# A change to a kernel

A Trainium2 kernel in raw Bass. Each change is traced through the code before it is run; then its result is given, and at the end why.

## The inputs

From the reference program:

~~~python
kernel_name = 'mk_seq_preln_d1_jaxref_r4_e9ffb5'
~~~

The reference program's inputs, by name, type and shape:

~~~text
L0_attn_x: float32 [2, 2048, 256]
L0_attn_Wq: float32 [256, 256]
L0_attn_bq: float32 [256]
L0_attn_Wk: float32 [256, 256]
L0_attn_bk: float32 [256]
L0_attn_Wv: float32 [256, 256]
L0_attn_bv: float32 [256]
L0_attn_Wo: float32 [256, 256]
L0_attn_bo: float32 [256]
L0_attn_decay_params: float32 [16, 2]
L0_attn_mix_weights: float32 [16, 2]
L0_ffn_W1: float32 [1024, 256]
L0_ffn_b1: float32 [1024]
L0_ffn_W2: float32 [256, 1024]
L0_ffn_b2: float32 [256]
~~~

## The kernel

This version passes the check below. Parts that the changes do not touch are left out, as marked.

~~~python
from contextlib import ExitStack
import concourse.bass as bass
from concourse import mybir
F32 = mybir.dt.float32
F16 = mybir.dt.float16
ALU = mybir.AluOpType
ACT = mybir.ActivationFunctionType
AX = mybir.AxisListType
P = 128
BATCH, SEQ, EMBED = 2, 2048, 256
HEADS, HEAD_DIM, DECAYS = 16, 16, 2
FF = 4 * EMBED
EC = EMBED // P
FC = FF // P
BLOCKS = SEQ // P
PAIRS = HEADS // 2
STEPS = BATCH * PAIRS
GROUP = 512
TILES = GROUP // P
GROUPS = BATCH * SEQ // GROUP
HALF = SEQ // 2
LEVELS = (1024, 512, 256, 128)
RAW = len(LEVELS)
ROWS = DECAYS * HEAD_DIM
SIDES = 2 * HEADS
STACK = 3 * ROWS
MAXROWS = 2
SCALE = 32.0
W_SCALE = 64.0
MAXUNIT = 1024.0
LN_EPS = 1e-5
Q_EPS = 1e-5
QUADS = 16
def lead(ap, n):
    p, x = ap.shape
    return ap.unsqueeze(1).broadcast_to([p, n, x])
def normalize(nc, dve, x, out, stats, mv, rstd, spare, step, sqrt_in, sqrt_out, sqrt_count, last):
# ... lines 38 to 45 left out
    dve.wait_ge(sqrt_out, sqrt_count)
    step(nc.vector.reciprocal(rstd[:], rstd[:]))
    for t in range(TILES):
        ins = nc.vector.tensor_scalar(out[:, t], x[:, t], mv[:, t, 0:1], rstd[:, t:t + 1], ALU.subtract, ALU.mult)
    last(ins)
def spread_hat(eng, scr, first, last):
    row = scr["hat_row"][first:last]
    return eng.dma_start(scr["hat"][first:last].rearrange("h p x -> p h x"),
                         row.unsqueeze(0).broadcast_to([P, last - first, 2 * P]))
def for_groups(eng, body):
    with eng.Fori(0, GROUPS // 2 - 1) as i:
        for u in range(2):
            body(2 * i + u, u, 2)
    body(GROUPS - 2, 0, 1)
    body(GROUPS - 1, 1, 0)
class PairBuilder:
    CHUNKS = 2 * (RAW + 1)
    def __init__(self, nc, scr, sb, sem):
        self.nc, self.scr = nc, scr
        self.hi = sb("hi", [P, RAW + 1, SEQ], F16)
        self.lo = sb("lo", [P, RAW + 1, SEQ], F16)
        self.qk = sb("qk", [P, SEQ])
        self.table = sb("table_in", [P, 2 * HALF])
        self.decayed = sb("decayed", [P, 2, HALF])
        self.qk_in = sem("qk_in")
        self.decayed_ready, self.hi_ready, self.lo_ready = sem("decayed_ready"), sem("hi_ready"), sem("lo_ready")
    LOADS = 6
    def load(self, sp, pair):
        half = P // 2
        tables = self.scr["table"].rearrange("(k h s) n x -> k h s n x", k=2, s=2)
        for k, name in enumerate(("q", "k")):
            rows = self.scr[name].rearrange("b m (h r) t -> (b m h) r t", r=ROWS)[pair]
            sp.dma_start(self.qk[k * half:(k + 1) * half], rows.unsqueeze(1).broadcast_to([ROWS, DECAYS, SEQ])
                         ).then_inc(self.qk_in, QUADS)
# ... lines 80 to 85 left out
    def loaded(self, builds):
        return self.LOADS * QUADS * (builds + 1)
    def at(self, c):
        return (RAW if c < 2 else (c - 2) // 2), c % 2
    def half_view(self, t, level, side):
        if level == RAW:
            return t[:, side * HALF:(side + 1) * HALF].unsqueeze(1)
        hs = LEVELS[level]
        return t.rearrange("p (r s x) -> p r s x", s=2, x=hs)[:, :, side, :]
    def factors(self, level, side):
        hs = LEVELS[level]
        part = self.table[:, 2 * HALF - hs:2 * HALF] if side == 0 else self.table[:, 0:hs]
        return lead(part, HALF // hs)
    def source(self, c):
        level, side = self.at(c)
        if level == RAW:
            return self.half_view(self.qk[:], level, side)
        return self.decayed[:, c % 2].rearrange("p (r x) -> p r x", x=LEVELS[level])
    def w_rows(self):
        return self.qk[:], self.table[:]
    def w_turned(self):
        return (self.hi[:, 0].rearrange("p (c f) -> p c f", c=EC), self.hi[:, 1].rearrange("p (c e) -> p c e", c=FC))
    def w_turns(self):
        w1t, w2t = self.w_turned()
        return [w1t[:, q // 2, q % 2 * 512:(q % 2 + 1) * 512] for q in range(4)] + \
               [w2t[:, 2 * q:2 * q + 2].rearrange("p c e -> p (c e)") for q in range(4)]
    def ternary(self):
        return self.hi[:, 2], self.hi[:, 3]
    def sums_home(self):
        home = self.lo[:].rearrange("p l x -> p (l x)").bitcast(F32)
        size = 2 * EC * GROUP
        sums = [home[:, u * size:(u + 1) * size].rearrange("p (c r x) -> p c r x", c=EC, r=2) for u in range(2)]
        return sums, home[:, 2 * size:2 * size + EC * GROUP].rearrange("p (c x) -> p c x", c=EC)
    def below(self):
        return self.hi[:, 4]
    def multiply(self, ops, c):
        level, side = self.at(c)
        ops.tensor_tensor(self.source(c), self.half_view(self.qk[:], level, side),
                          self.factors(level, side), ALU.mult).then_inc(self.decayed_ready, 1)
    def cast(self, act, c, builds):
        level, side = self.at(c)
        if level < RAW:
            act.wait_ge(self.decayed_ready, (self.CHUNKS - 2) * builds + c - 1)
        self.nc.scalar.copy(self.half_view(self.hi[:, level], level, side), self.source(c)).then_inc(self.hi_ready, 1)
    def rest(self, eng, ops, c, builds):
        level, side = self.at(c)
        eng.wait_ge(self.hi_ready, self.CHUNKS * builds + c + 1)
        ops.tensor_tensor(self.half_view(self.lo[:, level], level, side), self.source(c),
                                     self.half_view(self.hi[:, level], level, side), ALU.subtract).then_inc(self.lo_ready, 1)
def token_block(nc, a, keep, builder, scr):
    ident, wot = keep["ident"], keep["wot"]
    with ExitStack() as ctx:
        def sb(name, shape, dt=F32):
            return ctx.enter_context(nc.sbuf_tensor(name, shape, dt))
        def sem(name):
            return ctx.enter_context(nc.semaphore(name))
        wn = sb("wn", [P, 4, EC, EMBED])
        wo_turned = sb("wo_turned", [P, EC, EMBED])
        w_hi = sb("w_hi", [P, 3, EC, EMBED], F16)
        w_lo = sb("w_lo", [P, 3, EC, EMBED], F16)
        bv_all = sb("bv_all", [P, EMBED])
        qbias = sb("qbias", [P, 2])
        kbias = sb("kbias", [P, 2])
# ... lines 149 to 157 left out
        hat = sb("hat", [HEADS, 2 * P])
        x = sb("x_tokens", [P, 2, TILES, EMBED])
        xt_hi = sb("xt_hi", [P, 2, EC, GROUP], F16)
        xt_lo = sb("xt_lo", [P, 2, EC, GROUP], F16)
# ... lines 162 to 168 left out
        turn = ctx.enter_context(nc.psum_tensor("turn", [P, EC, GROUP], F32))
        v_bank = ctx.enter_context(nc.psum_tensor("v_bank", [P, 2, 512], F32))
        qk_bank = ctx.enter_context(nc.psum_tensor("qk_bank", [P, 4, GROUP], F32))
# ... lines 172 to 187 left out
        DVE_STEPS = 3
        STORES = 1 + 2 + 2
        HALF_GROUPS = GROUPS // BATCH
# ... lines 191 to 193 left out
        def _(sp):
            def load_x(g, u):
                sp.dma_start(x[:, u], x_groups[g]).then_inc(x_loaded[u], QUADS)
            def store(b, at, kb, g, u, x_after=True):
                sp.wait_ge(v_taken, 2 * g + 4)
                sp.dma_start(scr["v"][b].rearrange("h p k c -> p h k c")[:, :, bass.ds(kb, TILES)],
                             v_out[:, u]).then_inc(stored[u], QUADS)
                if x_after:
# ... lines 202 to 205 left out
                for m in range(2):
                    sp.dma_start(scr["k"][b, m, :, bass.ds(at, GROUP)], k_out[:, u, m, :]).then_inc(stored[u], QUADS)
                for m in range(2):
                    sp.dma_start(scr["q"][b, m, :, bass.ds(at, GROUP)], q_out[:, u, m, :]).then_inc(stored[u], QUADS)
            load_x(0, 0)
            for m, name in ((2, "Wv"), (1, "Wk"), (0, "Wq"), (3, "Wo")):
# ... lines 212 to 221 left out
            sp.wait_ge(tables_out, 2 * QUADS)
            spread_hat(sp, scr, 0, 2).then_inc(hat_spread, QUADS)
            for u in range(2):
                sp.wait_ge(stored[u], (HALF_GROUPS // 2 + 1) * STORES * QUADS)
# ... lines 226 to 234 left out
        def _(pool):
            steps = [0]
            def then(ins):
                steps[0] += 1
                ins.then_inc(pool_step, 1)
                pool.wait_ge(pool_step, steps[0])
# ... lines 241 to 275 left out
            pool.wait_ge(power_ready, 2)
            pool.dma_start(scr["table"], power[:]).then_inc(tables_out, QUADS)
            sides = ((0, P - 1, 2 * HALF - P + 1), (P - 1, P, 0))
            nc.gpsimd.memset(hat[:, 2 * P - 1:2 * P], 0.0)
# ... lines 280 to 287 left out
            pool.wait_ge(hat_ready, 1)
            pool.dma_start(scr["hat_row"], hat[:]).then_inc(tables_out, QUADS)
        @block.vector
        def _(dve):
            steps = [0]
            def first(ins):
                steps[0] += 1
                ins.then_inc(dve_first, 1)
                dve.wait_ge(dve_first, steps[0])
            def x_hat_of(g, u):
                taken = [0]
                def step(ins):
                    taken[0] += 1
                    ins.then_inc(dve_step, 1)
                    dve.wait_ge(dve_step, DVE_STEPS * g + taken[0])
                dve.wait_ge(x_loaded[u], QUADS * (g // 2 + 1))
                normalize(nc, dve, x[:, u], x[:, u], stats, mv, rstd, spare, step, sqrt_in, sqrt_out, g + 1,
                          lambda ins: ins.then_inc(hat_done, 1))
            def x_t_of(g, u):
                dve.wait_ge(xt_act, g + 2)
                dve.wait_ge(qk_done, 4 * g + 4)
                nc.vector.tensor_tensor(xt_lo[:, u], turn[:], xt_hi[:, u], ALU.subtract).then_inc(xt_dve, 1)
# ... lines 310 to 320 left out
            first(nc.vector.tensor_reduce(mix_hm[:], mix_h[:], AX.X, ALU.add))
            first(nc.vector.reciprocal(mix_hm[:], mix_hm[:]))
            first(nc.vector.tensor_scalar(mix_h[:], mix_h[:], mix_hm[:, 0:1], None, ALU.mult))
            first(nc.vector.tensor_scalar(mix_hat[:], mix_h[0:HEADS], 0.5, None, ALU.mult))
# ... lines 325 to 333 left out
            def product(c):
                if c == 2:
                    dve.wait_ge(builder.qk_in, builder.loaded(0))
                if c >= 4:
                    dve.wait_ge(builder.lo_ready, c - 1)
                builder.multiply(nc.vector, c)
            def rest(c):
                builder.rest(dve, nc.vector, c, 0)
# ... lines 342 to 380 left out
        def _(act):
# ... lines 382 to 384 left out
            for name, tile in (("bq", q_bias_in), ("bk", k_bias_in)):
                act.dma_start(tile[:], a[name].rearrange("(c p) -> p c", p=P),
                              allow_slow_non_contiguous=True).then_inc(small_in, QUADS)
            act.dma_start(bv_all[:], bass.AP(a["bv"].tensor, 0, [[0, P], [1, EMBED]])).then_inc(small_in, QUADS)
            for name, tile in (("bo", keep["bo_all"]), ("b2", keep["b2_all"])):
                act.dma_start(tile[:], bass.AP(a[name].tensor, 0, [[0, P], [1, EMBED]])).then_inc(later_in, QUADS)
            act.dma_start(keep["b1_col"][:], a["b1"].rearrange("(c p) -> p c", p=P),
                          allow_slow_non_contiguous=True).then_inc(later_in, QUADS)
            def root(g):
                act.wait_ge(sqrt_in, g + 1)
                nc.scalar.activation(rstd[:], rstd[:], ACT.Sqrt).then_inc(sqrt_out, 1)
            def x_t_of(g, u):
                act.wait_ge(turned, g + 2)
                act.wait_ge(qk_done, 4 * g + 4)
                nc.scalar.copy(xt_hi[:, u], turn[:]).then_inc(xt_act, 1)
# ... lines 400 to 439 left out
        def _(pe):
            def turn_x(g, u):
                pe.wait_ge(hat_done, g + 1)
                pe.wait_ge(xt_dve, g + 1)
                pe.wait_ge(xt_act, g + 1)
                for c in range(EC):
                    for t in range(TILES):
                        last = nc.tensor.transpose(turn[:, c, t * P:(t + 1) * P], x[:, u, t, c * P:(c + 1) * P], ident[:])
                last.then_inc(turned, 1)
            def turn_w(m):
                for ec in range(EC):
                    for fc in range(EC):
                        src = wo_turned if m == 3 else wn[:, m]
                        last = nc.tensor.transpose(qk_bank[:, m, (ec * EC + fc) * P:(ec * EC + fc + 1) * P],
                                                   src[:, fc, ec * P:(ec + 1) * P], ident[:])
                last.then_inc(w_turned, 1)
# ... lines 456 to 460 left out
            for m in (2, 1, 0, 3):
                if m == 3:
                    pe.wait_ge(wo_ready, 2)
                turn_w(m)
            pe.wait_ge(w_taken, 4)
            pe.wait_ge(w_lo_ready, 3)
            def body(g, u, more):
                pe.wait_ge(xt_dve, g + 2)
                pe.wait_ge(xt_act, g + 2)
                pe.wait_ge(v_taken, 2 * g + 2)
                parts = [(c, x_part, w_part) for c in range(EC)
                         for x_part, w_part in ((xt_hi, w_hi), (xt_lo, w_hi), (xt_hi, w_lo))]
                for t in range(TILES):
                    for j, (c, x_part, w_part) in enumerate(parts):
                        last = nc.tensor.matmul(v_bank[:, t // 2, (t % 2) * EMBED:(t % 2 + 1) * EMBED],
                                                x_part[:, u, c, t * P:(t + 1) * P], w_part[:, 2, c],
                                                start=(j == 0), stop=(j == len(parts) - 1), skip_group_check=True)
                    if t % 2:
                        last.then_inc(v_done, 1)
                if more >= 1:
                    turn_x(g + 1, 1 - u)
                for k, (w, m) in enumerate(((1, 0), (1, 1), (0, 0), (0, 1))):
                    if k == 0:
                        pe.wait_ge(k_taken, 2 * g + 2)
                    if k == 2:
                        pe.wait_ge(q_taken, 2 * g + 2)
                    for j, (c, x_part, w_part) in enumerate(parts):
                        last = nc.tensor.matmul(qk_bank[:, k], w_part[:, w, c, m * P:(m + 1) * P], x_part[:, u, c],
                                                start=(j == 0), stop=(j == len(parts) - 1))
                    last.then_inc(qk_done, 1)
            for_groups(pe, body)
SLOTS = BLOCKS * 2
UNIT_SLOTS = BLOCKS // 2
UNITS = 4
LEAD = UNIT_SLOTS + 4
RING = 3
ITEMS = 4
RED_SLOT, TURN_SLOT = 4, 5
RING_STEP = ITEMS * SLOTS + UNITS
AHEAD_ITEMS = ITEMS * LEAD + 1
EXPS = 2 * SLOTS
W_TURNS = 8
TOTAL_BANK = RING - 1
INVERT_SLOTS = (9, 10)
ATTN_SLOT, TOTAL_SLOT, ROOT_SLOT, Z_SLOT, SPLIT_SLOT = 22, 23, 24, 26, 27
W_SLOT = SLOTS - 5
def for_steps(body):
    for i in range(STEPS):
        body(i, i, i + 1 < STEPS)
def ring_item(slot, k):
    turns = sum(1 for s in range(min(slot, 0), max(slot, 0)) if s % UNIT_SLOTS == TURN_SLOT and s >= 1 - UNIT_SLOTS)
    return ITEMS * slot + k + (turns if slot > 0 else -turns)
def turn_item(slot, more):
    return ring_item(slot, ITEMS) if more or slot < SLOTS - LEAD else ring_item(SLOTS - LEAD, 0)
def turn_taken(slot, more, o):
    return RING_STEP * o + turn_item(slot, more) + AHEAD_ITEMS + 1
def score_parts(block, side):
    at = block * P
    parts = []
    for level, hs in enumerate(LEVELS):
        mate = (at // hs) ^ 1
        for col in range(mate * hs, (mate + 1) * hs, min(hs, 512)):
            parts.append((level, col, min(hs, 512)))
    parts.append((RAW, at, P))
    return [p for p in parts if side is None or p[1] // HALF == side]
def attention_and_ffn_block(nc, a, keep, builder, scr, out):
    ident, wot = keep["ident"], keep["wot"]
    w1t, w2t = builder.w_turned()
    PART = HEADS * GROUP // P
    with ExitStack() as ctx:
        def sb(name, shape, dt=F32):
            return ctx.enter_context(nc.sbuf_tensor(name, shape, dt))
        def sem(name):
            return ctx.enter_context(nc.semaphore(name))
        q_stack = [sb(f"q_stack{h}", [STACK + MAXROWS, 2, RAW + 1, HALF], F16) for h in range(2)]
        k_stack = [sb(f"k_stack{h}", [STACK + MAXROWS, RAW + 1, SEQ], F16) for h in range(2)]
        probs = sb("probs", [P, 4, HALF])
        diag = [sb(f"diag{h}", [P, BLOCKS, P]) for h in range(2)]
        mask = [sb(f"mask{h}", [P, P]) for h in range(2)]
        v_ones = [sb(f"v_ones{h}", [P, BLOCKS, ROWS]) for h in range(2)]
        part_max = sb("part_max", [P, 2, UNIT_SLOTS, 5])
        row_max = sb("row_max", [P, 2, UNIT_SLOTS])
        max_repeated = sb("max_repeated", [P, MAXROWS * RAW, UNIT_SLOTS])
        max_rows = sb("max_rows", [MAXROWS * RAW * UNIT_SLOTS, P], F16)
        unit = sb("unit", [P, 1])
        warm = sb("warm", [P, 1])
        ones = sb("ones", [P, P])
        abs_sum = sb("abs_sum", [P, 2])
        cut = sb("cut", [P, 2])
        neg_cut = sb("neg_cut", [P, 2])
        heads_out = sb("heads_out", [P, 2, 512])
        tile = [ctx.enter_context(nc.psum_tensor(f"tile{t}", [P, 2, 512], F32)) for t in range(2)]
        ring = ctx.enter_context(nc.psum_tensor("ring", [P, RING + 1, 512], F32))
        acc = ring[:, RING]
        sums_in, early_inv = builder.sums_home()
        heads = [sums_in[u][:, :, 0] for u in range(2)]
        inv_all = [early_inv, sb("inv_next", [P, EC, GROUP])[:]]
        x_in = diag[0][:].rearrange("p b x -> p (b x)").rearrange("p (u t e) -> p u t e", u=2, t=TILES)
        y = builder.decayed[:].rearrange("p u (t e) -> p u t e", t=TILES)
        z = sb("z", [P, TILES, EMBED])
        z_hi = sb("z_hi", [P, EC, GROUP], F16)
        z_lo = sb("z_lo", [P, EC, GROUP], F16)
        hidden = probs[:].rearrange("p b (f x) -> p (b f) x", x=GROUP)
        h_hi = diag[1][:].rearrange("p b x -> p (b x)").bitcast(F16).rearrange("p (f x) -> p f x", f=FC)
        h_lo = builder.qk[:].bitcast(F16).rearrange("p (f x) -> p f x", f=FC)
        result = builder.table[:].rearrange("p (u t e) -> p u t e", u=2, t=TILES)
        p_sums_in = sb("p_sums_in", [P, 2, 2, PART])
        p_sums = sb("p_sums", [P, PART])
        inv = sb("inv", [P, PART])
        stats = sb("stats2", [P, TILES, 6])
        mv = sb("mv2", [P, TILES, 2])
        rstd = sb("rstd2", [P, TILES])
        b2_part = sb("b2_part", [P, 2, EMBED], F16)
        b2_rest = sb("b2_rest", [P, EMBED])
        b2_rows = sb("b2_rows", [P, EMBED], F16)
        pick = sb("pick", [P, P], F16)
        attn = ring[:, 0:2].rearrange("p b (t e) -> p (b t) e", e=EMBED)
        turn = ring[:, 0:2]
        down = ring[:, 2:4].rearrange("p b (t e) -> p (b t) e", e=EMBED)
        def up(f):
            return tile[f // 2 % 2][:, f % 2]
        tile_full = sem("tile_full")
        exp_done = sem("exp_done")
        probs_used = sem("probs_used")
        ring_full = sem("ring_full")
        ring_free = sem("ring_free")
        acc_full, acc_free = sem("acc_full"), sem("acc_free")
        out_stored = [sem(f"out_stored{h}") for h in range(2)]
        blocks_seen = sem("blocks_seen")
        max_ready, max_seen = sem("max_ready"), sem("max_seen")
        repeated_ready = sem("repeated_ready")
        rows_in = sem("rows_in")
        diag_ready = sem("diag_ready")
        stack_free = [sem(f"stack_free{h}") for h in range(2)]
        raw_in = [sem(f"raw_in{h}") for h in range(2)]
        k_in = [[sem(f"k_in{h}_{x}") for x in range(2)] for h in range(2)]
        q_in = [[[sem(f"q_in{h}_{half}_{x}") for x in range(2)] for half in range(2)] for h in range(2)]
        mask_in = [sem(f"mask_in{h}") for h in range(2)]
        v_in = [sem(f"v_in{h}") for h in range(2)]
        qk_in, lo_ready = builder.qk_in, builder.lo_ready
        unit_ready, const_ready = sem("unit_ready"), sem("const_ready")
        hat_in = sem("hat_in")
        ffn_w_in, sums_ready = sem("ffn_w_in"), sem("sums_ready")
        total_ready, cuts_ready = sem("total_ready"), sem("cuts_ready")
        below_ready, ternary_ready = sem("below_ready"), sem("ternary_ready")
        w_turned, w_taken = sem("ffn_w_turned"), sem("ffn_w_taken")
        LO_ROWS = RAW * UNIT_SLOTS
        CHUNKS = builder.CHUNKS
        PART_DMAS = 3
        w_rows = builder.w_rows()
        ternary, below = builder.ternary(), builder.below()
        w_turns = builder.w_turns()
        def turn_bank(q):
            return ring[:, (TOTAL_BANK + q) % RING]
        sums_loaded = [sem(f"sums_loaded{u}") for u in range(2)]
        x_loaded = [sem(f"x_loaded2_{u}") for u in range(2)]
        stored = [sem(f"out_done{u}") for u in range(2)]
        sums_added, heads_ready, x_bias_ready = sem("sums_added"), sem("heads_ready"), sem("x_bias_ready")
        attn_done, y_ready, stats_ready, mv_ready = sem("attn_done"), sem("y_ready"), sem("stats_ready"), sem("mv_ready")
        sqrt_in, sqrt_out, rstd_ready = sem("sqrt_in2"), sem("sqrt_out2"), sem("rstd_ready")
        z_ready, turned = sem("z_ready"), sem("turned2")
        z_hi_ready, z_lo_ready = sem("z_hi_ready"), sem("z_lo_ready")
        up_done, up_taken, h_lo_ready = sem("up_done"), sem("up_taken"), sem("h_lo_ready")
        down_done, result_ready = sem("down_done"), sem("result_ready")
        p_sums_loaded = [sem(f"p_sums_loaded{u}") for u in range(2)]
        p_sums_added, inv_ready, inv_stored = sem("p_sums_added"), sem("inv_ready"), sem("inv_stored")
        inv_in = [sem(f"inv_in{u}") for u in range(2)]
        b2_step, b2_ready = sem("b2_step"), sem("b2_ready")
        LAG = 2
        x_groups = a["x"].rearrange("b s e -> (b s) e").rearrange("(g t p) e -> g p t e", t=TILES, p=P)
        out_groups = out.rearrange("b s e -> (b s) e").rearrange("(g t p) e -> g p t e", t=TILES, p=P)
        out_scr = scr["out"].rearrange("b f (c h) (r q k d) t -> k b f q c r d h t", c=EC, r=2, q=2, k=2)[0]
        p_scr = scr["out"].rearrange("b f h (r q k d) t -> k d b f q r h t", r=2, q=2, k=2)[1, 0]
        FIRST_HALF = QUADS * (1 + 2 * PAIRS)
        ALL_STEPS = QUADS * (1 + 2 * STEPS)
        def place(g):
            return g // 4, g // 2 % 2, g % 2
        block = ctx.enter_context(nc.Block())
        masks = bass.AP(scr["hat"].tensor, P - 1, [[4 * P * P, PAIRS], [2 * P * P, 2], [2 * P - 1, P], [1, P]])
        order = [("rest", 0), ("rest", 1), ("product", 2)]
        for c in range(3, CHUNKS):
            order += [("product", c), ("rest", c - 1)]
        order.append(("rest", CHUNKS - 1))
        pool_steps = (order[:5], order[5:14], order[14:], [])
        hi_slot = (0, 1, 3, 4, 6, 8, 9, 11, 13, 15)
        @block.sync
        def _(sp):
            def load_part(h, k, done, level, count, first, columns):
                row = (2 * k + h) * ROWS
                hi, lo = builder.hi, builder.lo
                for j, part in enumerate((hi, lo, hi) if k else (hi, hi, lo)):
                    src = part[row:row + ROWS, level:level + count, first:first + columns]
                    if k:
                        dst = k_stack[h][j * ROWS:(j + 1) * ROWS, level:level + count, first:first + columns]
                    elif columns == HALF:
                        dst = q_stack[h][j * ROWS:(j + 1) * ROWS, first // HALF, level:level + count, :]
                    else:
                        dst = q_stack[h][j * ROWS:(j + 1) * ROWS, :, level]
                    sp.dma_start(dst, src).then_inc(done, QUADS)
            def load_raw(h, builds):
                sp.wait_ge(lo_ready, CHUNKS * (builds - 1) + 2)
                for k in range(2):
                    load_part(h, k, raw_in[h], RAW, 1, 0, SEQ)
            def load_q(h, half, x):
                load_part(h, 0, q_in[h][half][x], 2 * x, 2, half * HALF, HALF)
            def load_k(h, x):
                load_part(h, 1, k_in[h][x], 2 * x, 2, 0, SEQ)
            def load_v(h, pair):
                sp.dma_start(v_ones[h][:], scr["v"].rearrange("b (h s) p k c -> (b h) s p k c", s=2)[pair, h]
                             ).then_inc(v_in[h], QUADS)
            def load_mask(h, pair):
                if pair >= 1:
                    sp.wait_ge(hat_in, QUADS)
                sp.dma_start(mask[h][:], masks[pair % PAIRS, h]
                             ).then_inc(mask_in[h], QUADS)
            def store_max_rows(h, half, taken):
                sp.wait_ge(ring_free, taken)
                sp.dma_start(q_stack[h][STACK:STACK + MAXROWS, half, 0:RAW],
                             max_rows[:]).then_inc(rows_in, QUADS)
            def store_out(i, u):
                sp.wait_ge(acc_free, UNITS * i + u + 2)
                h, half = u // 2, u % 2
                row = (i // PAIRS) * HEADS + i * 2 + (half * HEADS + h)
                sp.dma_start(scr["out"].rearrange("b f h r t -> (b f h) r t")[row], heads_out[:, u % 2]
                             ).then_inc(out_stored[u % 2], QUADS)
            def load_p_sums(g):
                u = g % 2
                if g >= 2:
                    sp.wait_ge(inv_ready, g - 1)
                for r in range(2):
                    sp.dma_start(p_sums_in[:, u, r], p_scr[place(g)][r].rearrange("h (j x) -> h j x", x=PART)
                                 ).then_inc(p_sums_loaded[u], QUADS)
            def load_sums(g):
                u = g % 2
                if g >= 2:
                    sp.wait_ge(attn_done, g - 1)
                for c in range(EC):
                    for r in range(2):
                        sp.dma_start(sums_in[u][:, c, r], out_scr[place(g)][c, r]).then_inc(sums_loaded[u], QUADS)
            def load_x(g):
                u = g % 2
                if g >= 2:
                    sp.wait_ge(y_ready, g - 1)
                sp.dma_start(x_in[:, u], x_groups[g]).then_inc(x_loaded[u], QUADS)
            def store_inverse(g):
                sp.wait_ge(inv_ready, g + 1)
                sp.dma_start(scr["inv"][g], inv[:]).then_inc(inv_stored, QUADS)
            def spread_inverse(g):
                u = g % 2
                if g >= 2:
                    sp.wait_ge(heads_ready, g - 1)
                sp.wait_ge(inv_stored, (g + 1) * QUADS)
                rows = scr["inv"][g].rearrange("(c h j) x -> c h (j x)", c=EC, h=HEADS // EC)
                for c in range(EC):
                    sp.dma_start(inv_all[u][:, c], rows[c].unsqueeze(0).broadcast_to([HEAD_DIM, HEADS // EC, GROUP])
                                 ).then_inc(inv_in[u], QUADS)
            def store_result(g):
                sp.wait_ge(result_ready, g + 1)
                sp.dma_start(out_groups[g], result[:, g % 2]).then_inc(stored[g % 2], QUADS)
            for x in range(2):
                load_k(0, x)
                load_q(0, 0, x)
            load_mask(0, 0)
            load_raw(0, 1)
            load_mask(1, 0)
            for x in range(2):
                load_q(0, 1, x)
            load_v(0, 0)
            load_raw(1, 1)
            for x in range(2):
                load_q(1, 0, x)
            builder.load(sp, 1)
            store_max_rows(0, 0, turn_taken(TURN_SLOT - UNIT_SLOTS, True, 0))
            def step(i, o, more):
                sp.wait_ge(stack_free[1], i + 1)
                for x in range(2):
                    load_k(1, x)
                    load_q(1, 1, x)
                sp.wait_ge(acc_free, UNITS * i + 1)
                load_v(1, i)
                if o > 0:
                    store_out(i - 1, UNITS - 1)
                store_max_rows(0, 1, turn_taken(TURN_SLOT, more, o))
                if o == 0:
                    spread_hat(sp, scr, 2, HEADS).then_inc(hat_in, QUADS)
                if o == STEPS - 1:
                    for h in range(2):
                        sp.wait_ge(out_stored[h], FIRST_HALF)
                    load_p_sums(0)
                    load_p_sums(1)
                    sp.wait_ge(lo_ready, CHUNKS * STEPS)
                    for m, (name, chunks) in enumerate((("W1", FC), ("W2", EC))):
                        sp.dma_start(w_rows[m].rearrange("p (c e) -> p c e", c=chunks),
                                     a[name].rearrange("(c p) e -> p c e", p=P)).then_inc(ffn_w_in, QUADS)
                    for h in range(2):
                        sp.wait_ge(raw_in[h], 2 * PART_DMAS * QUADS * STEPS)
                        for done in (*q_in[h][0], *q_in[h][1], *k_in[h]):
                            sp.wait_ge(done, PART_DMAS * QUADS * STEPS)
                    load_sums(0)
                    load_sums(1)
                if more:
                    sp.wait_ge(blocks_seen, SLOTS * i + BLOCKS + 1)
                    load_mask(0, i + 1)
                    load_raw(0, i + 2)
                store_out(i, 0)
                if o == STEPS - 1:
                    for g in range(2):
                        store_inverse(g)
                    for g in range(2):
                        spread_inverse(g)
                if more:
                    sp.wait_ge(lo_ready, CHUNKS * (i + 1) + 6)
                    load_q(0, 0, 0)
                store_max_rows(1, 0, turn_taken(UNIT_SLOTS + TURN_SLOT, more, o))
                if more:
                    sp.wait_ge(stack_free[0], i + 1)
                    load_k(0, 0)
                    sp.wait_ge(lo_ready, CHUNKS * (i + 2))
                    load_q(0, 0, 1)
                    load_k(0, 1)
                    for x in range(2):
                        load_q(0, 1, x)
                store_out(i, 1)
                if more:
                    load_v(0, i + 1)
                if o == STEPS - 1:
                    load_x(0)
                    load_x(1)
                store_max_rows(1, 1, turn_taken(2 * UNIT_SLOTS + TURN_SLOT, more, o))
                if o == STEPS - 1:
                    load_p_sums(2)
                    load_p_sums(3)
                if i + 2 < STEPS:
                    builder.load(sp, i + 2)
                if more:
                    sp.wait_ge(blocks_seen, SLOTS * i + 2 * BLOCKS + 1)
                    load_mask(1, i + 1)
                    load_raw(1, i + 2)
                store_out(i, 2)
                if more:
                    for x in range(2):
                        load_q(1, 0, x)
                    store_max_rows(0, 0, turn_taken(3 * UNIT_SLOTS + TURN_SLOT, more, o))
                if o == STEPS - 1:
                    load_x(2)
                    store_inverse(2)
                    spread_inverse(2)
                    store_out(i, UNITS - 1)
            for_steps(step)
            load_sums(2)
            for g in range(GROUPS):
                if g >= 1:
                    store_result(g - 1)
                if g == 0:
                    for h in range(2):
                        sp.wait_ge(out_stored[h], ALL_STEPS)
                if g + 4 < GROUPS:
                    load_p_sums(g + 4)
                if g + 3 < GROUPS:
                    store_inverse(g + 3)
                    spread_inverse(g + 3)
                    load_sums(g + 3)
                    load_x(g + 3)
                if g == 1:
                    for h in range(2):
                        sp.wait_ge(mask_in[h], QUADS * STEPS)
                        sp.wait_ge(v_in[h], QUADS * STEPS)
                    sp.wait_ge(qk_in, builder.loaded(STEPS - 1))
                    sp.wait_ge(rows_in, QUADS * UNITS * STEPS)
            store_result(GROUPS - 1)
            for u in range(2):
                sp.wait_ge(stored[u], GROUPS // 2 * QUADS)
        @block.gpsimd
        def _(pool):
            def free(c, builds):
                if c == 2:
                    pool.wait_ge(qk_in, builder.loaded(builds))
                pool.wait_ge(lo_ready, CHUNKS * builds + max(c - 1, 2))
            def diag_minus_max(h, half, count):
                pool.wait_ge(max_ready, count)
                part = diag[h][:, half * UNIT_SLOTS:(half + 1) * UNIT_SLOTS]
                nc.gpsimd.tensor_tensor(part, part, row_max[:, half].unsqueeze(2).broadcast_to([P, UNIT_SLOTS, P]),
                                        ALU.subtract).then_inc(diag_ready, 1)
            def add_out_bias(g):
                pool.wait_ge(x_loaded[g % 2], QUADS * (g // 2 + 1))
                nc.gpsimd.tensor_tensor(x_in[:, g % 2], x_in[:, g % 2], lead(keep["bo_all"][:], TILES), ALU.add
                                        ).then_inc(x_bias_ready, 1)
            def divide(g):
                u = g % 2
                pool.wait_ge(sums_loaded[u], 2 * EC * QUADS * (g // 2 + 1))
                nc.gpsimd.tensor_tensor(heads[u], sums_in[u][:, :, 0], sums_in[u][:, :, 1], ALU.add
                                        ).then_inc(sums_added, 1)
                pool.wait_ge(inv_in[u], EC * QUADS * (g // 2 + 1))
                pool.wait_ge(sums_added, g + 1)
                nc.gpsimd.tensor_tensor(heads[u], heads[u], inv_all[u], ALU.mult).then_inc(heads_ready, 1)
            def split_out_bias():
                steps = [0]
                def then(ins):
                    steps[0] += 1
                    ins.then_inc(b2_step, 1)
                    pool.wait_ge(b2_step, steps[0])
# ... lines 862 to 864 left out
                then(nc.gpsimd.tensor_copy(b2_part[:, 0], b2_all[:]))
                then(nc.gpsimd.tensor_tensor(b2_rest[:], b2_all[:], b2_part[:, 0], ALU.subtract))
                then(nc.gpsimd.tensor_copy(b2_part[:, 1], b2_rest[:]))
                for part in range(3):
                    then(nc.gpsimd.memset(pick[part * 32:part * 32 + 1], 1.0))
                then(nc.gpsimd.tensor_copy(b2_rows[0:1], b2_part[0:1, 0]))
                then(nc.gpsimd.tensor_copy(b2_rows[32:33], b2_part[32:33, 1]))
                nc.gpsimd.tensor_tensor(b2_rows[64:65], b2_rest[64:65], b2_part[64:65, 1], ALU.subtract
                                        ).then_inc(b2_ready, 1)
                pool.wait_ge(b2_ready, 1)
# ... lines 875 to 894 left out
        def _(act):
            def cast(c, builds):
                if c == 0:
                    act.wait_ge(qk_in, builder.loaded(builds))
                    for h in range(2):
                        act.wait_ge(raw_in[h], 2 * PART_DMAS * QUADS * builds)
                level, side = builder.at(c)
                if side == 0 and level in (0, 2):
                    for h in range(2):
                        for done in (q_in[h][0][level // 2], q_in[h][1][level // 2], k_in[h][level // 2]):
                            act.wait_ge(done, PART_DMAS * QUADS * builds)
                builder.cast(act, c, builds)
            def root(g):
                act.wait_ge(sqrt_in, g + 1)
                nc.scalar.activation(rstd[:], rstd[:], ACT.Sqrt).then_inc(sqrt_out, 1)
            def split_z(g):
                act.wait_ge(turned, g + 1)
                nc.scalar.copy(z_hi[:], turn[:]).then_inc(z_hi_ready, 1)
            def relu(g, f):
                bias = keep["b1_col"][:, f:f + 1]
                act.wait_ge(up_done, FC * g + f + 1)
                nc.scalar.activation(h_hi[:, f], up(f), ACT.Relu, bias=bias)
                nc.scalar.activation(hidden[:, f], up(f), ACT.Relu, bias=bias).then_inc(up_taken, 1)
# ... lines 918 to 925 left out
            def repeat_max(par, count):
                act.wait_ge(max_ready, count)
                nc.scalar.copy(max_repeated[:], row_max[:, par].unsqueeze(1).broadcast_to([P, MAXROWS * RAW, UNIT_SLOTS])
                               ).then_inc(repeated_ready, 1)
# ... lines 930 to 932 left out
            def step(i, o, more):
                def take_unit(u):
                    act.wait_ge(acc_full, UNITS * i + u + 1)
                    act.wait_ge(out_stored[u % 2], QUADS * (2 * i + u // 2 + 1))
                    nc.scalar.copy(heads_out[:, u % 2], acc[:]).then_inc(acc_free, 1)
                for s in range(SLOTS):
# ... lines 939 to 948 left out
                    for c in range(CHUNKS):
                        if more and hi_slot[c] == s:
                            cast(c, i + 1)
                    if not more and s == ROOT_SLOT:
                        root(0)
                    if not more and s == SPLIT_SLOT:
                        split_z(0)
                if o == STEPS - 1:
# ... lines 957 to 960 left out
                    relu(g, f)
                    if f == 3 and g + 1 < GROUPS:
                        root(g + 1)
                if g + 1 < GROUPS:
                    split_z(g + 1)
        @block.vector
        def _(dve):
            def ring_bank(n):
                return ring[:, n % RING]
            def max_block(slot, b, i, o=0):
                h, q = b // BLOCKS % 2, b % BLOCKS
                out = part_max[:, b // UNIT_SLOTS % 2, b % UNIT_SLOTS]
                for k in range(ITEMS):
                    n = ring_item(slot, k)
                    if q == 0 and k == ITEMS - 1:
                        dve.wait_ge(mask_in[h], QUADS * (i + 1 + b // SLOTS))
                    dve.wait_ge(ring_full, RING_STEP * o + n + AHEAD_ITEMS + 1)
                    if k < ITEMS - 1:
                        nc.vector.tensor_reduce(out[:, k:k + 1], ring_bank(n), AX.X, ALU.max).then_inc(ring_free, 1)
                        continue
                    nc.vector.tensor_reduce(out[:, 3:4], ring_bank(n)[:, 0:3 * P], AX.X,
                                            ALU.max).then_inc(blocks_seen, 1)
                    nc.vector.tensor_tensor_reduce(out=diag[h][:, q], in0=ring_bank(n)[:, 3 * P:4 * P], in1=mask[h][:],
                                                   scale=1.0, scalar=-3.0e38, op0=ALU.mult, op1=ALU.max,
                                                   accum_out=out[:, 4:5]).then_inc(ring_free, 1)
            def finish_max(par, seen, count):
                dve.wait_ge(blocks_seen, seen)
                if count is not None:
                    dve.wait_ge(diag_ready, count)
                nc.vector.tensor_reduce(row_max[:, par], part_max[:, par], AX.X, ALU.max).then_inc(max_ready, 1)
            def split_max(slot, unit_count, more=True, o=0):
                n = turn_item(slot, more)
                dve.wait_ge(ring_full, RING_STEP * o + n + AHEAD_ITEMS + 1)
                if unit_count is not None:
                    dve.wait_ge(rows_in, QUADS * unit_count)
                src = ring_bank(n)[0:MAXROWS * LO_ROWS, 0:P]
                nc.vector.tensor_scalar(max_rows[:], src, -1.0 / MAXUNIT, None, ALU.mult).then_inc(max_seen, 1)
                dve.wait_ge(max_seen, (unit_count if unit_count is not None else 0) + 1)
                nc.vector.scalar_tensor_tensor(out=max_rows[LO_ROWS:], in0=src[LO_ROWS:], scalar=-1.0 / MAXUNIT,
                                               in1=max_rows[LO_ROWS:], op0=ALU.mult,
                                               op1=ALU.subtract).then_inc(ring_free, 1)
            def invert(g):
                u = g % 2
                dve.wait_ge(p_sums_loaded[u], 2 * QUADS * (g // 2 + 1))
                if g >= 1:
                    dve.wait_ge(inv_stored, QUADS * g)
                nc.vector.tensor_tensor(p_sums[:], p_sums_in[:, u, 0], p_sums_in[:, u, 1], ALU.add).then_inc(p_sums_added, 1)
                dve.wait_ge(p_sums_added, g + 1)
                nc.vector.reciprocal(inv[:], p_sums[:]).then_inc(inv_ready, 1)
            def divide(g):
                u = g % 2
                dve.wait_ge(sums_loaded[u], 2 * EC * QUADS * (g // 2 + 1))
                nc.vector.tensor_tensor(heads[u], sums_in[u][:, :, 0], sums_in[u][:, :, 1], ALU.add
                                        ).then_inc(sums_added, 1)
                dve.wait_ge(inv_in[u], EC * QUADS * (g // 2 + 1))
                dve.wait_ge(sums_added, g + 1)
                nc.vector.tensor_tensor(heads[u], heads[u], inv_all[u], ALU.mult).then_inc(heads_ready, 1)
            def residual(g):
                dve.wait_ge(attn_done, g + 1)
                dve.wait_ge(x_bias_ready, g + 1)
                if g >= 2:
                    dve.wait_ge(result_ready, g - 1)
                nc.vector.tensor_tensor(y[:, g % 2], attn, x_in[:, g % 2], ALU.add).then_inc(y_ready, 1)
                dve.wait_ge(y_ready, g + 1)
                for t in range(TILES):
                    ins = nc.vector.bn_stats(stats[:, t], y[:, g % 2, t])
                ins.then_inc(stats_ready, 1)
            def variance(g):
                dve.wait_ge(stats_ready, g + 1)
                for t in range(TILES):
                    ins = nc.vector.bn_aggr(mv[:, t], stats[:, t])
                ins.then_inc(mv_ready, 1)
                dve.wait_ge(mv_ready, g + 1)
                nc.vector.tensor_scalar(rstd[:], mv[:, :, 1], LN_EPS, None, ALU.add).then_inc(sqrt_in, 1)
            def normal(g):
                dve.wait_ge(sqrt_out, g + 1)
                nc.vector.reciprocal(rstd[:], rstd[:]).then_inc(rstd_ready, 1)
                dve.wait_ge(rstd_ready, g + 1)
                if g >= 1:
                    dve.wait_ge(turned, g)
                for t in range(TILES):
                    ins = nc.vector.tensor_scalar(z[:, t], y[:, g % 2, t], mv[:, t, 0:1], rstd[:, t:t + 1],
                                                  ALU.subtract, ALU.mult)
                ins.then_inc(z_ready, 1)
            def rest_z(g):
                dve.wait_ge(z_hi_ready, g + 1)
                nc.vector.tensor_tensor(z_lo[:], turn, z_hi[:], ALU.subtract).then_inc(z_lo_ready, 1)
            def rest_h(g, f):
                dve.wait_ge(up_taken, FC * g + f + 1)
                nc.vector.tensor_tensor(h_lo[:, f], hidden[:, f], h_hi[:, f], ALU.subtract).then_inc(h_lo_ready, 1)
            def add_down(g):
                u = g % 2
                dve.wait_ge(down_done, g + 1)
                if g >= 2:
                    dve.wait_ge(stored[u], QUADS * (g // 2))
                nc.vector.tensor_tensor(result[:, u], down, y[:, u], ALU.add).then_inc(result_ready, 1)
            def sum_weight(m):
                dve.wait_ge(ffn_w_in, 2 * QUADS)
                nc.vector.tensor_reduce(abs_sum[:, m:m + 1], w_rows[m], AX.X, ALU.add,
                                        apply_absolute_value=True).then_inc(sums_ready, 1)
            def cut_weights():
                dve.wait_ge(total_ready, 1)
                nc.vector.tensor_scalar(cut[:], ring[:, TOTAL_BANK, 0:2], 1.0 / (FF * EMBED), Q_EPS, ALU.mult, ALU.add
                                        ).then_inc(cuts_ready, 1)
                dve.wait_ge(cuts_ready, 1)
                nc.vector.tensor_scalar(neg_cut[:], cut[:], -0.5, None, ALU.mult)
                nc.vector.tensor_scalar(cut[:], cut[:], 0.5, None, ALU.mult).then_inc(cuts_ready, 1)
            def mark_below(m):
                dve.wait_ge(cuts_ready, 2)
                if m == 1:
                    dve.wait_ge(ternary_ready, 1)
                nc.vector.tensor_scalar(below, w_rows[m], neg_cut[:, m:m + 1], None, ALU.is_lt).then_inc(below_ready, 1)
            def make_ternary(m):
                dve.wait_ge(below_ready, m + 1)
                nc.vector.scalar_tensor_tensor(out=ternary[m], in0=w_rows[m], scalar=cut[:, m:m + 1], in1=below,
                                               op0=ALU.is_gt, op1=ALU.subtract).then_inc(ternary_ready, 1)
            def take_turn(q):
                dve.wait_ge(w_turned, q + 1)
                nc.vector.tensor_copy(w_turns[q], turn_bank(q)).then_inc(w_taken, 1)
# ... lines 1080 to 1145 left out
        def _(pe):
# ... lines 1147 to 1171 left out
            def turn_max(slot, count, more=True, o=0):
                n = turn_item(slot, more)
                pe.wait_ge(ring_free, RING_STEP * o + n + AHEAD_ITEMS - RING + 1)
                pe.wait_ge(repeated_ready, count)
                nc.tensor.transpose(ring[0:MAXROWS * LO_ROWS, n % RING, 0:P],
                                    max_repeated[:].rearrange("p r b -> p (r b)"), ident[:]).then_inc(ring_full, 1)
# ... lines 1178 to 1223 left out
            def turn_z(g):
                pe.wait_ge(z_ready, g + 1)
                for c in range(EC):
                    for t in range(TILES):
                        last = nc.tensor.transpose(turn[:, c, t * P:(t + 1) * P], z[:, t, c * P:(c + 1) * P], ident[:])
                last.then_inc(turned, 1)
# ... lines 1230 to 1243 left out
            def down_bias(g):
                if g == 0:
                    pe.wait_ge(b2_ready, 1)
                    pe.wait_ge(w_taken, W_TURNS)
                    pe.wait_ge(acc_free, UNITS * STEPS + 1)
                else:
                    pe.wait_ge(result_ready, g)
                for t in range(TILES):
                    nc.tensor.matmul(down[:, t], pick[:], b2_rows[:], start=(t % 2 == 0), stop=False,
                                     skip_group_check=True)
            def down_product(g, f):
                pe.wait_ge(h_lo_ready, FC * g + f + 1)
                for part in (h_hi, h_lo):
                    for t in range(TILES):
                        last = nc.tensor.matmul(down[:, t], part[:, f, t * P:(t + 1) * P], w2t[:, f], start=False,
                                                stop=(f == FC - 1 and part is h_lo), skip_group_check=True)
                if f == FC - 1:
                    last.then_inc(down_done, 1)
            def total_weights():
                pe.wait_ge(sums_ready, 2)
                nc.tensor.matmul(ring[:, TOTAL_BANK, 0:2], ones[:], abs_sum[:], start=True, stop=True).then_inc(total_ready, 1)
# ... lines 1265 to 1288 left out
            def step(i, o, more):
                for s in range(SLOTS):
# ... lines 1291 to 1314 left out
                    if s % UNIT_SLOTS == TURN_SLOT and (more or s + UNIT_SLOTS < SLOTS):
                        turn_max(s, UNITS * i + s // UNIT_SLOTS + 2, more, o)
                    if not more and s == ATTN_SLOT:
                        attn_product(0)
                    if not more and s == TOTAL_SLOT:
                        total_weights()
                    if not more and s == Z_SLOT:
                        turn_z(0)
                    if not more and s >= W_SLOT and s < W_SLOT + W_TURNS // 2:
# ... lines 1324 to 1340 left out
INPUTS = {"x": "L0_attn_x", "Wq": "L0_attn_Wq", "bq": "L0_attn_bq", "Wk": "L0_attn_Wk", "bk": "L0_attn_bk",
# ... lines 1342 to 1344 left out
def build(nc, a, out):
    scr = {
        "inv": nc.dram_tensor("inv_scratch", [GROUPS, P, HEADS * GROUP // P], F32).ap(),
        "q": nc.dram_tensor("q_scratch", [BATCH, 2, P, SEQ], F32).ap(),
        "k": nc.dram_tensor("k_scratch", [BATCH, 2, P, SEQ], F32).ap(),
        "v": nc.dram_tensor("v_scratch", [BATCH, HEADS, P, BLOCKS, ROWS], F32).ap(),
        "table": nc.dram_tensor("table_scratch", [SIDES, DECAYS, 2 * HALF], F32).ap(),
        "hat_row": nc.dram_tensor("hat_row_scratch", [HEADS, 2 * P], F32).ap(),
        "hat": nc.dram_tensor("hat_scratch", [HEADS, P, 2 * P], F32).ap(),
        "out": nc.dram_tensor("out_scratch", [BATCH, 2, HEADS, P, GROUP], F32).ap(),
    }
    with ExitStack() as ctx:
        def sb(name, shape, dt=F32):
            return ctx.enter_context(nc.sbuf_tensor(name, shape, dt))
        keep = {"ident": sb("ident", [P, P]), "ident16": sb("ident16", [P, P], F16),
                "wot": sb("wot", [P, EC, EMBED]), "bo_all": sb("bo_all", [P, EMBED]), "b2_all": sb("b2_all", [P, EMBED]),
                "b1_col": sb("b1_col", [P, FC])}
        with ExitStack() as scores:
            builder = PairBuilder(nc, scr, lambda name, shape, dt=F32: scores.enter_context(nc.sbuf_tensor(name, shape, dt)),
                                  lambda name: scores.enter_context(nc.semaphore(name)))
            token_block(nc, a, keep, builder, scr)
            attention_and_ffn_block(nc, a, keep, builder, scr, out)
def kernel(**inputs):
    import numpy as np
# ... lines 1369 to 1372 left out
    for short, name in INPUTS.items():
        array = np.ascontiguousarray(inputs[name])
        arrays[f"in_{short}"] = array
        a[short] = nc.dram_tensor(f"in_{short}", array.shape, mybir.dt.from_np(array.dtype), kind="ExternalInput").ap()
    out = nc.dram_tensor("out", (BATCH, SEQ, EMBED), F32, kind="ExternalOutput").ap()
# ... lines 1378 to 1381 left out
~~~

## The check

Each version is built for the chip and then run in the instruction-level simulator with its race detector on. The run must end, and the outputs must be finite and agree with the reference within bounds. A version can fail by a data race, a semaphore race, a deadlock, NaN or inf, wrong values, a read of memory that it has not written, or a refusal by the build. The simulator fills memory that was never written with NaN and refuses most reads of bytes that still belong to an earlier tile.

## Change 1, to the kernel above

~~~diff
--- before.py
+++ after.py
@@ -502,7 +502,7 @@
 W_TURNS = 8
 TOTAL_BANK = RING - 1
 INVERT_SLOTS = (9, 10)
-ATTN_SLOT, TOTAL_SLOT, ROOT_SLOT, Z_SLOT, SPLIT_SLOT = 22, 23, 24, 26, 27
+ATTN_SLOT, TOTAL_SLOT, ROOT_SLOT, Z_SLOT, SPLIT_SLOT = 22, 23, 24, 25, 26
 W_SLOT = SLOTS - 5
 def for_steps(body):
     for i in range(STEPS):
@@ -566,7 +566,7 @@
         result = builder.table[:].rearrange("p (u t e) -> p u t e", u=2, t=TILES)
         p_sums_in = sb("p_sums_in", [P, 2, 2, PART])
         p_sums = sb("p_sums", [P, PART])
-        inv = sb("inv", [P, PART])
+        inv = sb("inv", [P, 2, PART])
         stats = sb("stats2", [P, TILES, 6])
         mv = sb("mv2", [P, TILES, 2])
         rstd = sb("rstd2", [P, TILES])
@@ -704,7 +704,7 @@
                 sp.dma_start(x_in[:, u], x_groups[g]).then_inc(x_loaded[u], QUADS)
             def store_inverse(g):
                 sp.wait_ge(inv_ready, g + 1)
-                sp.dma_start(scr["inv"][g], inv[:]).then_inc(inv_stored, QUADS)
+                sp.dma_start(scr["inv"][g], inv[:, g % 2]).then_inc(inv_stored, QUADS)
             def spread_inverse(g):
                 u = g % 2
                 if g >= 2:
@@ -802,12 +802,12 @@
                         load_q(1, 0, x)
                     store_max_rows(0, 0, turn_taken(3 * UNIT_SLOTS + TURN_SLOT, more, o))
                 if o == STEPS - 1:
+                    load_sums(2)
                     load_x(2)
                     store_inverse(2)
                     spread_inverse(2)
                     store_out(i, UNITS - 1)
             for_steps(step)
-            load_sums(2)
             for g in range(GROUPS):
                 if g >= 1:
                     store_result(g - 1)
@@ -1002,11 +1002,11 @@
             def invert(g):
                 u = g % 2
                 dve.wait_ge(p_sums_loaded[u], 2 * QUADS * (g // 2 + 1))
-                if g >= 1:
-                    dve.wait_ge(inv_stored, QUADS * g)
+                if g >= 2:
+                    dve.wait_ge(inv_stored, QUADS * (g - 1))
                 nc.vector.tensor_tensor(p_sums[:], p_sums_in[:, u, 0], p_sums_in[:, u, 1], ALU.add).then_inc(p_sums_added, 1)
                 dve.wait_ge(p_sums_added, g + 1)
-                nc.vector.reciprocal(inv[:], p_sums[:]).then_inc(inv_ready, 1)
+                nc.vector.reciprocal(inv[:, u], p_sums[:]).then_inc(inv_ready, 1)
             def divide(g):
                 u = g % 2
                 dve.wait_ge(sums_loaded[u], 2 * EC * QUADS * (g // 2 + 1))
~~~

### Trace

1. The hunks, in order.
- `Z_SLOT` goes 26 to 25 and `SPLIT_SLOT` 27 to 26. This moves `turn_z(0)` on the tensor queue (PSUM `ring[:, 0:2]`, semaphores `z_ready`, `turned`) and `split_z(0)` on the scalar queue (`z_hi_ready`).
- `inv` becomes `[P, 2, PART]`, with `PART` = 16·512/128 = 64, so it grows by 256 bytes per partition.
- `store_inverse(g)` reads `inv[:, g % 2]` and still increments the single `inv_stored` by 16.
- `load_sums(2)` moves from after `for_steps` to the last step, before `load_x(2)`. It touches `sums_in[0]`, `attn_done` and `sums_loaded[0]`.
- `invert(g)` waits on `inv_stored` only from g = 2, for `QUADS * (g - 1)`, and writes `inv[:, u]`.

2. Slots. Is `turn_z(0)` at slot 25 stuck, or does it overwrite a live bank? It waits `pe.wait_ge(z_ready, g + 1)`, which `normal(0)` supplies after `sqrt_out` reaches 1; `root(0)` stays at scalar slot 24. At the tail, scores run `LEAD` = 12 slots ahead, so score items for slot 31 belong near slot 19. `attn` already took banks 0 and 1 at slot 22, and its reader `residual(0)` precedes `normal(0)` on the vector queue. A raised `z_ready` therefore follows that read. `split_z(0)` at scalar slot 26 waits for `turned`, and the root it depends on lies earlier on its own queue. The slots of `normal` and `rest_z` on the vector queue, and the waits of the weight turns, are in left-out lines. The printed edges show no cycle.

3. Shape of `inv`. `inv[:, u]` is `[P, 64]`, the same shape as `p_sums` and `scr["inv"][g]`. Both operands of the reciprocal are fp32 in SBUF. `invert(0)` writes half 0 and `store_inverse(0)` reads half 0; g = 1 uses half 1. `p_sums` stays single: `invert(1)` writes it after `invert(0)`'s reciprocal read it, and `p_sums_added` guards the read after each write. The growth is 256 bytes, and the left-out allocations prevent a total.

4. `load_sums(2)`. Does it overwrite sums still being read? Its wait is `attn_done >= 1`. `sums_in[0]` is read by `divide(0)` and then, as `heads[0]`, by the attention product that raises `attn_done`, so the wait covers the reuse. Its source is `out_scr[place(2)]`, with `place(2)` = (0, 1, 0), which is batch 0. The queue earlier passed `sp.wait_ge(out_stored[h], FIRST_HALF)` for both h, so batch 0's stores have landed. On `sums_loaded[0]`, group 0's 4 DMAs bring 64 and group 2's bring 128. `divide(0)` waited for 64 before anything raised `attn_done`, so its count cannot mix with the new one.

5. Could that move block the sync queue? `attn_done` rises at tensor slot 22. The next entry, `load_x(2)`, waits `y_ready >= 1`, and `residual(0)` raises that only after `attn_done >= 1`. The stronger wait was already at this place, before `store_out(i, UNITS - 1)`. The new one therefore adds no circular wait.

6. The `inv_stored` counts before the change. `invert(1)` waited `inv_stored >= 16`, so `inv_ready` = 2 came only after store 0 had fully landed. `store_inverse(1)` waits `inv_ready >= 2`. Stores 0 and 1 could therefore never be in flight together, although no sync-queue wait on `inv_stored` stood between them.

7. The counts after it:
- `invert(0)`: no wait on `inv_stored`; `inv_ready` = 1.
- `invert(1)`: no wait on `inv_stored` either; `inv_ready` = 2 as soon as the vector engine gets there.
- Sync queue: `for g in range(2): store_inverse(g)` passes `inv_ready >= 1`, issues store 0, passes `inv_ready >= 2` and issues store 1. Nothing in between waits for store 0.
- Then `spread_inverse(0)` runs `sp.wait_ge(inv_stored, 16)`, and `spread_inverse(1)` waits for 32.

With both stores in flight, `inv_stored` can receive increments from either. Is the value 16 then proof of store 0?

8. Do the two stores finish in order because they share the sync queue? The Trainium skill's DMA page says completion is not FIFO per issuing engine. It also says that two DMAs in flight on one semaphore can let a wait pass on the later one's increments before the earlier has landed. Each store here covers 128 partitions, so 16 engines add one each. Twelve increments of store 0 and four of store 1 already make 16. `spread_inverse(0)` may then read `scr["inv"][0]` while four engines' shares of it are missing.

9. Might another edge order store 0 before store 1? `load_p_sums(2)` waits `inv_ready >= 1`, which concerns the reciprocal and no store. `invert(2)` waits `inv_stored >= 16`, but comes after `invert(1)` raised `inv_ready` to 2. The slots between `invert(0)` and `invert(1)` (`INVERT_SLOTS = (9, 10)`) give time, and vector waits in `max_block` concern ring items and masks. The printed lines contain no edge from store 0's completion to `inv_ready` = 2.

10. The same count guards the buffer: `invert(2)` writes `inv[:, 0]` after `inv_stored >= 16`, meant as "store 0 has read half 0". On the sync queue, `load_p_sums(2)`, for which `invert(2)` waits first, comes after `spread_inverse(1)`'s wait for 32, so the first ambiguous wait met is `spread_inverse(0)`'s.

11. Later groups. `store_inverse(2)` follows `spread_inverse(1)`'s wait for 32, so stores 0 and 1 have landed before store 2. For g = 3 and on, each `spread_inverse` waits for its own total before the next store is issued; the last, g = 7, waits for 128 with all eight stores counted. `invert(3)` waits for 32, and store 2 cannot begin before 32 has been reached. Only groups 0 and 1 overlap.

12. Weighing. The slot shift, the new shapes and the earlier `load_sums(2)` close on printed lines. The removed `inv_stored >= 16` in `invert(1)` was the sole printed edge keeping two stores on one semaphore apart, and the wait for 16 in `spread_inverse(0)` is now satisfiable by different increments. The unordered DRAM read of `scr["inv"][0]` is the consequence of that same wait, so a semaphore race ranks ahead of a data race. Usual timing would likely still give right numbers, so the forecast is that the race detector objects to the `inv_stored` wait.

Verdict before the run: it fails with a semaphore race (chance of passing: 10 in 100).

### Result

The version was refused by the build.

~~~text
AssertionError: ran out of SBUF while allocating tensor pick (dt.float16[128, 128]); need 256B, have 128B (base=229216, top=229344)
  line 1378, in kernel: build(nc, a, out)
  line 1366, in build: attention_and_ffn_block(nc, a, keep, builder, scr, out)
  line 576, in attention_and_ffn_block: pick = sb("pick", [P, P], F16)
  line 532, in sb: return ctx.enter_context(nc.sbuf_tensor(name, shape, dt))
~~~

## Trying a fix

The allocator says that `pick` needs 256 bytes per partition while 229344 - 229216 leaves 128. Change 1 made `inv` `[P, 2, PART]`; `PART` is 64, so it took 256 bytes more and left `pick` 128 short. Without that growth `pick` would end at 229216. A repair must return at least 128 bytes. `p_sums` holds exactly 256: `invert` can put the sum in `inv[:, u]` and take the reciprocal in place, keeping both halves. The refusal also hid the fault of steps 7 and 8: stores 0 and 1 can be in flight together on `inv_stored`, so a count of 16 need not mean store 0. A wait in `store_inverse` for the earlier stores separates them, takes no new semaphore and leaves `invert(1)` free of the removed wait.

~~~diff
--- before.py
+++ after.py
@@ -566,5 +566,4 @@
         result = builder.table[:].rearrange("p (u t e) -> p u t e", u=2, t=TILES)
         p_sums_in = sb("p_sums_in", [P, 2, 2, PART])
-        p_sums = sb("p_sums", [P, PART])
         inv = sb("inv", [P, 2, PART])
         stats = sb("stats2", [P, TILES, 6])
@@ -704,4 +703,6 @@
                 sp.dma_start(x_in[:, u], x_groups[g]).then_inc(x_loaded[u], QUADS)
             def store_inverse(g):
+                if g >= 1:
+                    sp.wait_ge(inv_stored, QUADS * g)
                 sp.wait_ge(inv_ready, g + 1)
                 sp.dma_start(scr["inv"][g], inv[:, g % 2]).then_inc(inv_stored, QUADS)
@@ -1005,7 +1006,7 @@
                 if g >= 2:
                     dve.wait_ge(inv_stored, QUADS * (g - 1))
-                nc.vector.tensor_tensor(p_sums[:], p_sums_in[:, u, 0], p_sums_in[:, u, 1], ALU.add).then_inc(p_sums_added, 1)
+                nc.vector.tensor_tensor(inv[:, u], p_sums_in[:, u, 0], p_sums_in[:, u, 1], ALU.add).then_inc(p_sums_added, 1)
                 dve.wait_ge(p_sums_added, g + 1)
-                nc.vector.reciprocal(inv[:, u], p_sums[:]).then_inc(inv_ready, 1)
+                nc.vector.reciprocal(inv[:, u], inv[:, u]).then_inc(inv_ready, 1)
             def divide(g):
                 u = g % 2
~~~

The allocations return to their old total, so `pick` fits and ends at 229216. The sum is written after the wait that frees its half, and `p_sums_added` orders the reciprocal after it. Store 1 is issued only after `inv_stored` reaches 16, so the waits for 16 and 32 count the intended stores. The new wait depends only on a store already issued. The main remaining risk is a circular wait from `Z_SLOT` 25 through left-out lines of the step loops. Chance of passing: 80 in 100.

The patched version passed the check.

The run confirms the space repair and the whole patched version, which was not run on a chip. It cures the shortage, and by the code also the ambiguous count of 16, though no run tested either wait arrangement alone. The patch gives up having stores 0 and 1 in flight together; one `inv_stored` semaphore per half would keep that. `invert(1)` still fills its own half without the removed wait.

## Why change 1 failed

The rule is the allocator's, seen in the message: a tensor is refused when fewer bytes per partition remain than it needs, and that precedes any simulated race. Before the change, `inv` as `[P, PART]` left 384 bytes ahead of `pick`.

The second rule is the one step 8 takes from the Trainium skill's DMA page. Until the change, the wait in `invert(1)` kept it; no run met this hazard.

On a chip. The build refuses this version, so no program exists and nothing reaches a chip.

The trace in hindsight. Step 3 went wrong: "The growth is 256 bytes, and the left-out allocations prevent a total." It assumed that unseen lines held SBUF tensors of this block. The `sb` calls at the head of `attention_and_ffn_block`, with those of `PairBuilder` and `keep`, are printed up to `pick`, and the tensors of `token_block` are freed when its own `ExitStack` closes.

The printed shapes give 65536 bytes for the builder, 4896 for `keep` and 142128 for the attention tensors ahead of `pick`; with `pick` that is 212816. The limit on the Trainium skill's SBUF page, 224 KiB less 16 KiB, is 212992, so 176 bytes are left before any rounding. Five tensors of 4 or 8 bytes and one of 16 make rounding matter there. The message reports 128 bytes short instead, so 304 bytes lie outside this sum. The allocator's top of 229344, which is 32 below 224 KiB, accounts for 32 of them; the printed shapes do not show the rest, and the sum alone does not prove the refusal. So small a margin, with 256 bytes just added, should have made refusal the first forecast.

The counts in steps 7 to 9 hold, but step 12 ranked that hazard first although a refusal by the build precedes any simulated race. Step 12 also says that the new shapes "close on printed lines", although step 3 had made no total of the bytes. It says the same of the slot shift, although step 2 had found the slots of `normal` and `rest_z` and the waits of the weight turns in left-out lines.

To carry over. When a change enlarges an SBUF tensor in a kernel whose buffers nearly fill 224 KiB less the 16 KiB scratch, add up every printed shape in bytes before judging races, and treat a margin of a few hundred bytes as doubtful, since rounding and unprinted allocations can use it up and even 256 bytes can be refused.
